# A change to a kernel

A Trainium2 kernel in Tile for eight cores. Each change is traced through the code before it is run; then its result is given, and at the end why.

## The inputs

From the reference program:

~~~python
kernel_name = 'mk_macaron_d1_jaxref_r8_0da64a'
_drawn_inputs = setup_float32
def setup_float32(seed: int=0):
    np.random.seed(seed)
    _w = jnp.asarray
    def _L0_attn_setup():
        import jax, jax.numpy as jnp
        import numpy as np
        BATCH, SEQ, D_EMBED, N_HEADS, D_HEAD = (1, 256, 128, 16, 64)
        MASK_VAL = 10000000000.0
        key = jax.random.key(0)
        ks = jax.random.split(key, 5)
        s = 1.0 / np.sqrt(D_EMBED).astype(np.float32)
        return {'x': jax.random.normal(ks[0], (BATCH, SEQ, D_EMBED), jnp.float32), 'W_Q': jax.random.normal(ks[1], (N_HEADS, D_HEAD, D_EMBED), jnp.float32) * s, 'W_K': jax.random.normal(ks[2], (N_HEADS, D_HEAD, D_EMBED), jnp.float32) * s, 'W_V': jax.random.normal(ks[3], (N_HEADS, D_HEAD, D_EMBED), jnp.float32) * s, 'W_O': jax.random.normal(ks[4], (N_HEADS, D_EMBED, D_HEAD), jnp.float32) * s}
    _L0_attn_in = _L0_attn_setup()
    def _L0_ffn_setup():
        import jax, jax.numpy as jnp
        import numpy as np
        NEG_INF = jnp.float32(-1000000000.0)
        def _router(x, Wr, br, top_k=2):
            logits = jnp.einsum('bsd,de->bse', x, Wr) + br
            _, top_idx = jax.lax.top_k(logits, top_k)
            num_experts = logits.shape[-1]
            mask = jnp.any(top_idx[..., None] == jnp.arange(num_experts), axis=-2)
            sparse_logits = jnp.where(mask, logits, NEG_INF)
            weights = jax.nn.softmax(sparse_logits, axis=-1)
            return (weights, top_idx, mask)
        key = jax.random.key(0)
        ks = jax.random.split(key, 8)
        B, S, D, E, H = (4, 256, 128, 8, 512)
        sd = 1.0 / np.sqrt(D)
        sh = 1.0 / np.sqrt(H)
        x = jax.random.normal(ks[0], (B, S, D), dtype=jnp.float32)
        Wr = jax.random.normal(ks[1], (D, E), dtype=jnp.float32) * sd
        br = jnp.zeros((E,), dtype=jnp.float32)
        W1 = jax.random.normal(ks[2], (E, D, H), dtype=jnp.float32) * sd
        b1 = jnp.zeros((E, H), dtype=jnp.float32)
        W2 = jax.random.normal(ks[3], (E, H, D), dtype=jnp.float32) * sh
        b2 = jnp.zeros((E, D), dtype=jnp.float32)
        return {'x': x, 'Wr': Wr, 'br': br, 'W1': W1, 'b1': b1, 'W2': W2, 'b2': b2}
    _L0_ffn_in = _L0_ffn_setup()
    _d = {'L0_attn_x': _L0_attn_in['x'], 'L0_attn_W_Q': _L0_attn_in['W_Q'], 'L0_attn_W_K': _L0_attn_in['W_K'], 'L0_attn_W_V': _L0_attn_in['W_V'], 'L0_attn_W_O': _L0_attn_in['W_O'], 'L0_ffn_Wr': _L0_ffn_in['Wr'], 'L0_ffn_br': _L0_ffn_in['br'], 'L0_ffn_W1': _L0_ffn_in['W1'], 'L0_ffn_b1': _L0_ffn_in['b1'], 'L0_ffn_W2': _L0_ffn_in['W2'], 'L0_ffn_b2': _L0_ffn_in['b2']}
    _x0 = _d['L0_attn_x']
    _d['L0_attn_x'] = jax.random.normal(jax.random.fold_in(jax.random.key(0), 1), (8, 512, 128), dtype=_x0.dtype)
    del _x0
    return _d
def setup_float32(seed=0):
    import zlib
    import numpy as np
    out = dict(_drawn_inputs(seed))
    spreads = {'L0_ffn_br': (0.0, 0.1), 'L0_ffn_b1': (0.0, 0.1), 'L0_ffn_b2': (0.0, 0.1)}
    factors = {}
    for name, (base, spread) in spreads.items():
        noise = np.random.default_rng([zlib.crc32(name.encode()), seed]).standard_normal(out[name].shape)
        drawn = base * np.exp(spread * noise) if base else spread * noise
        out[name] = jnp.asarray(drawn.astype(out[name].dtype))
    for name, factor in factors.items():
        out[name] = (out[name] * factor).astype(out[name].dtype)
    return out
def setup_inputs():
    return {k: jnp.asarray(v).astype(jnp.bfloat16) for k, v in setup_float32(0).items()}
~~~

## The kernel

This version passes the check below.

~~~python
import concourse.bass as bass
import concourse.tile as tile
from concourse import mybir
from concourse.replica_groups import get_cc_xor_peer_info
F32 = mybir.dt.float32
BF16 = mybir.dt.bfloat16
ACTF = mybir.ActivationFunctionType
ALU = mybir.AluOpType
AX = mybir.AxisListType
NT = 4
D = 128
E = 8
HB = 4
H = 16
EPS = 1e-5
BIG = 3.0e38
MINF = -3.0e38
ZMIN, ZMAX = 1.0e-25, 1.0e25
MANUAL = {mybir.EngineType.PE, mybir.EngineType.Activation}
def input_shard_spec():
    return {"L0_attn_x": (("core_a", "core_b", "hbm"), None, None)}
class K:
    pass
def _big(k, shape, name):
    return k.ps_big.tile(shape, F32, name=name, tag="big")
def _sm(k, shape, dtype, name):
    return k.ps_sm.tile(shape, dtype, name=name, tag="sm")
def _norm_a(k, half, x, nm):
    nc = k.nc
    P = k.work
    st = P.tile([128, 2, 6], F32, name=f"st_{nm}{half}")
    mv = P.tile([128, 2, 2], F32, name=f"mv_{nm}{half}")
    rs = P.tile([128, 2], F32, name=f"rs_{nm}{half}")
    for j in range(2):
        nc.vector.bn_stats(out=st[:, j, :], in_=x[:, 2 * half + j, :])
    for j in range(2):
        nc.vector.bn_aggr(out=mv[:, j, :], in_=st[:, j, :])
    nc.vector.tensor_scalar(out=rs[:], in0=mv[:, :, 1], scalar1=EPS, scalar2=None, op0=ALU.add)
    nc.gpsimd.tensor_tensor(out=rs[:], in0=rs[:], in1=k.mhalf[:], op=ALU.pow)
    return mv, rs
def _norm_b(k, half, x, mv, rs, hi, c1):
    for j in range(2):
        k.nc.vector.tensor_scalar(
            out=hi[:, j, :c1], in0=x[:, 2 * half + j, :c1],
            scalar1=mv[:, j, 0:1], scalar2=rs[:, j : j + 1],
            op0=ALU.subtract, op1=ALU.mult,
        )
def _transpose_half(k, src, dst, act=False, n=2):
    nc = k.nc
    pt = _sm(k, [128, n, 128], BF16, "pt")
    for j in range(n):
        nc.tensor.transpose(pt[:, j, :], src[:, j, :], k.ident[:])
    if act:
        nc.scalar.activation(out=dst, in_=pt[:], func=ACTF.Copy)
    else:
        nc.vector.tensor_copy(out=dst, in_=pt[:])
class Ffn:
    def __init__(self, k, half, x, xout, nm, dve_relu=(), pool_acc=7):
        self.pool_acc = pool_acc
        self.k, self.nc, self.half, self.x, self.xout, self.dve_relu = k, k.nc, half, x, xout, dve_relu
        self.id = f"{nm}{half}"
        self.nm = nm
        P = k.work
        self.hi, self.lg, self.rep, self.wp = k.hi1[half], k.lg[half], k.rep[half], k.wp[half]
        self.hiT = P.tile([128, 2, 128], BF16, name=f"hiT_{self.id}")
        self.ns = 1 if x.dtype == BF16 else 2
        self.xT = P.tile([128, 2 * self.ns, 128], BF16, name=f"xT_{self.id}")
        self.w = P.tile([128, 2, E], F32, name=f"w_{self.id}")
        self.acc = P.tile([128, 2, D], F32, name=f"acc_{self.id}")
        self.h = {}
        self.y = {}
        self.t = {}
        self.ready = False
    def ln_a(self):
        self.mv, self.rs = _norm_a(self.k, self.half, self.x, self.nm)
    def ln_b(self):
        _norm_b(self.k, self.half, self.x, self.mv, self.rs, self.hi, D - 1)
    def ln(self):
        self.ln_a()
        self.ln_b()
    def tr(self):
        _transpose_half(self.k, self.hi, self.hiT[:])
    def split(self):
        k, nc = self.k, self.nc
        xs = self.x[:, 2 * self.half : 2 * self.half + 2, :]
        self.xp = k.work.tile([128, 4, D], BF16, name=f"xp_{self.id}")
        nc.scalar.activation(out=self.xp[:, 0:2, :], in_=xs, func=ACTF.Copy)
        nc.gpsimd.tensor_tensor(out=self.xp[:, 2:4, :], in0=xs, in1=self.xp[:, 0:2, :], op=ALU.subtract)
    def xtr(self, act=False):
        src = self.x[:, 2 * self.half : 2 * self.half + 2, :] if self.ns == 1 else self.xp
        _transpose_half(self.k, src, self.xT[:], act, n=2 * self.ns)
    def route(self):
        k, nc, P, lg, rep = self.k, self.nc, self.k.work, self.lg, self.rep
        pl = _sm(k, [128, 2, E], F32, "pl")
        terms = [(0, k.wch), (0, k.wcl), (1, k.wch)][: self.ns + 1]
        for j in range(2):
            for i, (part, wr) in enumerate(terms):
                nc.tensor.matmul(
                    pl[:, j, :], lhsT=self.xT[:, 2 * part + j, :], rhs=wr[:], start=(i == 0), stop=(i == len(terms) - 1)
                )
        for j in range(2):
            nc.vector.scalar_tensor_tensor(
                out=lg[:, j, 0:8], in0=pl[:, j, :], scalar=self.rs[:, j : j + 1], in1=k.brb[:],
                op0=ALU.mult, op1=ALU.add,
            )
        m8 = P.tile([128, 2, 8], F32, name=f"m8_{self.id}")
        for j in range(2):
            nc.vector.max(out=m8[:, j, :], in_=lg[:, j, :])
        self.ex = P.tile([128, 2, 8], F32, name=f"ex_{self.id}")
        nc.vector.tensor_tensor(
            out=self.ex[:], in0=lg[:, :, 0:8], in1=m8[:, :, 0:1].to_broadcast([128, 2, 8]), op=ALU.subtract
        )
        nc.vector.tensor_copy(out=rep[:, :, 0:2], in_=m8[:, :, 0:2])
        lr = P.tile([128, 2, 16], F32, name=f"lr_{self.id}")
        for j in range(2):
            nc.vector.match_replace(out=lr[:, j, :], in_to_replace=rep[:, j, :], in_values=lg[:, j, :], imm_value=BIG)
        self.mk = P.tile([128, 2, 8], F32, name=f"mk_{self.id}")
        nc.vector.tensor_tensor(out=self.mk[:], in0=lr[:, :, 0:8], in1=lg[:, :, 0:8], op=ALU.not_equal)
    def gate(self):
        nc, P, ex = self.nc, self.k.work, self.ex
        nc.scalar.activation(out=ex[:], in_=ex[:], func=ACTF.Exp)
        sm = P.tile([128, 2], F32, name=f"sm_{self.id}")
        nc.vector.tensor_tensor(out=ex[:], in0=ex[:], in1=self.mk[:], op=ALU.mult)
        nc.vector.reduce_sum(out=sm[:], in_=ex[:], axis=AX.X)
        nc.vector.reciprocal(out=sm[:], in_=sm[:])
        nc.vector.scalar_tensor_tensor(
            out=self.w[:], in0=ex[:], scalar=0.5, in1=sm[:].unsqueeze(2).to_broadcast([128, 2, 8]),
            op0=ALU.mult, op1=ALU.mult,
        )
        nc.vector.tensor_copy(out=self.wp[:, :, 0:E], in_=self.w[:])
    def U(self, e):
        k, nc = self.k, self.nc
        up = _big(k, [128, HB, 256], "up")
        for hb in range(HB):
            nc.tensor.matmul(
                up[:, hb, :], lhsT=k.w1[:, e, hb, :], rhs=self.hiT[:].rearrange("p a b -> p (a b)"), start=True, stop=True
            )
        h = k.hp.tile([128, HB, 256], BF16, name="h", tag="h")
        if e in self.dve_relu:
            nc.vector.tensor_scalar(out=h[:], in0=up[:], scalar1=0.0, scalar2=None, op0=ALU.max)
        else:
            nc.scalar.activation(out=h[:], in_=up[:], func=ACTF.Relu)
        self.h[e] = h
    def Ymm(self, e):
        k, nc = self.k, self.nc
        h = self.h.pop(e)
        if e == E - 1:
            ys = [_sm(k, [128, 128], F32, f"y{j}")[:] for j in range(2)]
        else:
            y = _sm(k, [128, 2, 128], F32, "y")
            ys = [y[:, j, :] for j in range(2)]
        for j in range(2):
            for hb in range(HB):
                nc.tensor.matmul(
                    ys[j], lhsT=h[:, hb, 128 * j : 128 * (j + 1)], rhs=k.w2[:, e, hb, :],
                    start=(hb == 0), stop=(hb == HB - 1),
                )
        self.y[e] = ys if e == E - 1 else y
    def Yev(self, e):
        k, nc, acc = self.k, self.nc, self.acc
        y = self.y.pop(e)
        if e < self.pool_acc:
            t = self.t[e] = k.tp.tile([128, 2, D], F32, name="t", tag="t")
            nc.vector.tensor_tensor(
                out=t[:], in0=y[:], in1=self.w[:, :, e : e + 1].to_broadcast([128, 2, D]), op=ALU.mult
            )
            if self.ready:
                self.add(e)
            return
        for j in range(2):
            nc.vector.scalar_tensor_tensor(
                out=self.xout[j] if e == E - 1 else acc[:, j, :],
                in0=y[j] if e == E - 1 else y[:, j, :], scalar=self.w[:, j, e : e + 1], in1=acc[:, j, :],
                op0=ALU.mult, op1=ALU.add,
            )
    def add(self, e):
        self.nc.gpsimd.tensor_tensor(out=self.acc[:], in0=self.t.pop(e)[:], in1=self.acc[:], op=ALU.add)
    def Y(self, e):
        self.Ymm(e)
        self.Yev(e)
    def bias_a(self):
        self.wT = self.k.work.tile([128, 2, 128], BF16, name=f"wT_{self.id}")
        _transpose_half(self.k, self.wp, self.wT[:])
    def bias_b(self):
        nc = self.nc
        pb = _sm(self.k, [128, 2, 128], F32, "pb")
        for j in range(2):
            nc.tensor.matmul(pb[:, j, :], lhsT=self.wT[:, j, :], rhs=self.k.b2p[:], start=True, stop=True)
        nc.vector.tensor_tensor(
            out=self.acc[:], in0=pb[:], in1=self.x[:, 2 * self.half : 2 * self.half + 2, :], op=ALU.add
        )
        self.ready = True
        if 0 in self.t:
            self.add(0)
def _prep_w1(k, e):
    nc = k.nc
    pw = _sm(k, [128, 512], F32, "pw")
    nc.tensor.matmul(pw[:], lhsT=k.shear[:], rhs=k.w1r[:, e, :], start=True, stop=True)
    nc.scalar.activation(
        out=k.w1[0 : D - 1, e, :, :].rearrange("d b p -> d (b p)"), in_=pw[0 : D - 1, :], func=ACTF.Copy
    )
def _prep_attn(k, g):
    nc = k.nc
    if g < 4:
        pg = _sm(k, [128, 4, D], F32, "pg")
        for i in range(4):
            h = 4 * g + i
            nc.tensor.matmul(pg[:, i, :], lhsT=k.wq[:, h, :], rhs=k.wk[:, h, :], start=True, stop=True)
        nc.scalar.activation(out=k.gT[:, 4 * g : 4 * g + 4, :], in_=pg[:], func=ACTF.Copy)
    elif g == 4:
        pv = _sm(k, [128, 8, D], BF16, "pv")
        for j in range(8):
            nc.tensor.transpose(pv[:, j, :], k.wv[:, j, :], k.ident[:])
        nc.vector.tensor_copy(out=k.wvT[:].rearrange("p a b -> p (a b)"), in_=pv[:].rearrange("p a b -> p (a b)"))
    else:
        po = _sm(k, [128, 8, D], BF16, "po")
        for j in range(8):
            nc.tensor.transpose(po[:, j, :], k.wo[:, 2 * j : 2 * j + 2, :].rearrange("p a b -> p (a b)"), k.ident[:])
        nc.vector.tensor_copy(out=k.woT[:], in_=po[:])
class Kv:
    def __init__(self, k, half, x1, act):
        self.k, self.half, self.x1, self.act = k, half, x1, act
        self.hi = k.work.tile([128, 2, D], BF16, name=f"hi_a{half}")
    def ln_a(self):
        self.mv, self.rs = _norm_a(self.k, self.half, self.x1, "a")
    def ln_b(self):
        _norm_b(self.k, self.half, self.x1, self.mv, self.rs, self.hi, D)
    def tr(self):
        t0 = 256 * self.half
        _transpose_half(self.k, self.hi, self.k.xT[:, t0 : t0 + 256].rearrange("d (p j) -> d j p", j=2))
    def g(self, g):
        k, nc, t0 = self.k, self.k.nc, 256 * self.half
        pk = _sm(k, [128, 2, 256], F32, "pk")
        for i in range(2):
            nc.tensor.matmul(pk[:, i, :], lhsT=k.gT[:, 2 * g + i, :], rhs=k.xT[:, t0 : t0 + 256], start=True, stop=True)
        if g in self.act:
            nc.scalar.activation(out=k.kp[:, 2 * g : 2 * g + 2, t0 : t0 + 256], in_=pk[:], func=ACTF.Copy)
        else:
            nc.vector.tensor_copy(out=k.kp[:, 2 * g : 2 * g + 2, t0 : t0 + 256], in_=pk[:])
    def v(self, n):
        k, nc = self.k, self.k.nc
        tb, i = 2 * self.half + n % 2, n // 2
        pvv = _sm(k, [128, 8, 64], F32, "pvv")
        nc.tensor.matmul(
            pvv[:].rearrange("p a b -> p (a b)"), lhsT=k.xT[:, tb * 128 : (tb + 1) * 128],
            rhs=k.wvT[:, 8 * i : 8 * i + 8, :].rearrange("p a b -> p (a b)"), start=True, stop=True,
        )
        nc.vector.tensor_copy(out=k.vaug[:, tb, 8 * i : 8 * i + 8, 0:64], in_=pvv[:])
class Attn:
    def __init__(self, k, half, x1, x2):
        self.k, self.nc, self.half, self.x1, self.x2 = k, k.nc, half, x1, x2
        self.zn = k.work.tile([128, 2, H, 64], BF16, name=f"zn{half}")
        self.zT = k.work.tile([128, 8, 256], BF16, name=f"zT{half}")
        self.W = 384 if half == 0 else 896
        self.p = {}
    def _mask(self, pr):
        p, nb = self.p[pr], self.W // 128
        diag = p[:].rearrange("p h (b c) -> p h b c", c=128)[:, :, nb - 3 : nb : 2, :]
        self.nc.gpsimd.affine_select(
            out=diag, in_=diag, pattern=[[0, 2], [0, 2], [1, 128]], compare_op=ALU.is_ge,
            fill=0.0, base=0, channel_multiplier=-1,
        )
    def S(self, n):
        k, nc, half, W = self.k, self.nc, self.half, self.W
        kp, xT = k.kp, k.xT
        pr = n if half == 0 else n // 2
        if pr not in self.p:
            self.p[pr] = k.pp.tile([128, 2, W], BF16, name="p", tag=f"p{half}")
        p = self.p[pr]
        if half == 0:
            s = _big(k, [128, 2, 512], "s")
            for i in range(2):
                h = 2 * pr + i
                nc.tensor.matmul(s[:, i, 0:256], lhsT=kp[:, h, 0:128], rhs=xT[:, 0:256], start=True, stop=True)
                nc.tensor.matmul(s[:, i, 256:384], lhsT=kp[:, h, 128:256], rhs=xT[:, 128:256], start=True, stop=True)
            nc.scalar.activation(out=p[:], in_=s[:, :, 0:384], func=ACTF.Exp, scale=0.125)
            self._mask(pr)
        else:
            s = _big(k, [128, 1024], "s")
            for kb in range(3):
                nc.tensor.matmul(
                    s[:, 256 * kb : 256 * kb + 256], lhsT=kp[:, n, 128 * kb : 128 * kb + 128],
                    rhs=xT[:, 256:512], start=True, stop=True,
                )
            nc.tensor.matmul(s[:, 768:896], lhsT=kp[:, n, 384:512], rhs=xT[:, 384:512], start=True, stop=True)
            nc.scalar.activation(out=p[:, n % 2, :], in_=s[:, 0:896], func=ACTF.Exp, scale=0.125)
            if n % 2 == 1:
                self._mask(pr)
    def Z(self, pr):
        k, nc, half = self.k, self.nc, self.half
        p = self.p[pr]
        z = _sm(k, [128, 2, 2, 65], F32, "z")
        for j in range(2):
            qb = 2 * half + j
            for i in range(2):
                for kb in range(qb + 1):
                    c0 = 256 * kb + 128 * j if kb < 2 * half + 1 else 256 * kb
                    nc.tensor.matmul(
                        z[:, j, i, :], lhsT=p[:, i, c0 : c0 + 128], rhs=k.vaug[:, kb, 2 * pr + i, :],
                        start=(kb == 0), stop=(kb == qb),
                    )
        rz = k.zall[:, 2 * half : 2 * half + 2, 2 * pr : 2 * pr + 2]
        nc.vector.reciprocal(out=rz, in_=z[:, :, :, 64])
        nc.vector.tensor_tensor(
            out=self.zn[:, :, 2 * pr : 2 * pr + 2, :], in0=z[:, :, :, 0:64],
            in1=rz.unsqueeze(3).to_broadcast([128, 2, 2, 64]), op=ALU.mult,
        )
    def T(self, q):
        nc = self.nc
        pz = _sm(self.k, [128, 2, 256], BF16, "pz")
        for u in range(2):
            for j in range(2):
                hh = 4 * q + 2 * u
                nc.tensor.transpose(
                    pz[:, u, 128 * j : 128 * (j + 1)],
                    self.zn[:, j, hh : hh + 2, :].rearrange("p a b -> p (a b)"), self.k.ident[:],
                )
        nc.vector.tensor_copy(out=self.zT[:, 2 * q : 2 * q + 2, :], in_=pz[:])
    def O(self):
        nc, half = self.nc, self.half
        pa = _sm(self.k, [128, 2, D], F32, "pa")
        zTj = self.zT[:].rearrange("p i (q j) -> p i j q", j=2)
        for j in range(2):
            for i in range(8):
                nc.tensor.matmul(pa[:, j, :], lhsT=zTj[:, i, j, :], rhs=self.k.woT[:, i, :], start=(i == 0), stop=(i == 7))
        nc.vector.tensor_tensor(
            out=self.x2[:, 2 * half : 2 * half + 2, :], in0=pa[:], in1=self.x1[:, 2 * half : 2 * half + 2, :], op=ALU.add
        )
class Range:
    def __init__(self, k, flag):
        self.k, self.nc, self.flag = k, k.nc, flag
    def inside(self):
        k, nc, P = self.k, self.nc, self.k.work
        rz = k.zall[:].rearrange("p a b -> p (a b)")
        low = P.tile([128, NT * H], F32, name="low")
        self.ok = P.tile([128, NT * H], BF16, name="ok")
        nc.vector.tensor_scalar(out=low[:], in0=rz, scalar1=1.0 / ZMAX, scalar2=None, op0=ALU.is_ge)
        nc.vector.scalar_tensor_tensor(
            out=self.ok[:], in0=rz, scalar=1.0 / ZMIN, in1=low[:], op0=ALU.is_le, op1=ALU.mult
        )
    def share(self):
        self.ps = _sm(self.k, [128, NT * H], F32, "share")
        self.nc.tensor.matmul(self.ps[:], lhsT=self.k.mean128[:], rhs=self.ok[:], start=True, stop=True)
    def decide(self):
        nc, P = self.nc, self.k.work
        least = P.tile([128, 1], F32, name="least")
        nc.vector.tensor_reduce(out=least[:], in_=self.ps[:], axis=AX.X, op=ALU.min)
        self.bad = P.tile([128, 1], mybir.dt.int32, name="bad")
        nc.vector.tensor_scalar(out=self.bad[:], in0=least[:], scalar1=0.999, scalar2=None, op0=ALU.is_lt)
        nc.vector.tensor_scalar(
            out=self.flag, in0=least[:].to_broadcast([128, 2]), scalar1=0.999, scalar2=None, op0=ALU.is_lt
        )
def _redo(k, x1, x2, xo, attns):
    nc, P = k.nc, k.work
    kph = P.tile([128, 512], BF16, name="r_k")
    vh = P.tile([128, NT, 64], BF16, name="r_v")
    s = P.tile([128, 512], F32, name="r_s")
    pn = P.tile([128, 512], BF16, name="r_p")
    pT = P.tile([128, NT, 128], BF16, name="r_pT")
    m = P.tile([128, 1], F32, name="r_m")
    r = P.tile([128, 1], F32, name="r_r")
    with tc_loop(k, H) as h:
        nc.vector.tensor_copy(out=kph[:], in_=k.kp[:, bass.ds(h, 1), :].rearrange("p a b -> p (a b)"))
        nc.vector.tensor_copy(out=vh[:], in_=k.vaug[:, :, bass.ds(h, 1), 0:64].rearrange("p t a b -> p t (a b)"))
        for qb in range(NT):
            n = 128 * (qb + 1)
            ps = _big(k, [128, 512], "r_ps")
            nc.tensor.matmul(ps[:, :n], lhsT=k.xT[:, n - 128 : n], rhs=kph[:, :n], start=True, stop=True)
            nc.vector.tensor_copy(out=s[:, :n], in_=ps[:, :n])
            nc.gpsimd.affine_select(
                out=s[:, n - 128 : n], in_=s[:, n - 128 : n], pattern=[[-1, 128]], compare_op=ALU.is_ge,
                fill=-1.0e10, base=0, channel_multiplier=1,
            )
            nc.vector.reduce_max(out=m[:], in_=s[:, :n], axis=AX.X)
            nc.vector.tensor_scalar(out=m[:], in0=m[:], scalar1=-0.125, scalar2=None, op0=ALU.mult)
            nc.scalar.activation(out=s[:, :n], in_=s[:, :n], func=ACTF.Exp, scale=0.125, bias=m[:])
            nc.vector.reduce_sum(out=r[:], in_=s[:, :n], axis=AX.X)
            nc.vector.reciprocal(out=r[:], in_=r[:])
            nc.vector.tensor_scalar(out=pn[:, :n], in0=s[:, :n], scalar1=r[:], scalar2=None, op0=ALU.mult)
            pt = _sm(k, [128, NT, 128], BF16, "r_pt")
            for kb in range(qb + 1):
                nc.tensor.transpose(pt[:, kb, :], pn[:, 128 * kb : 128 * kb + 128], k.ident[:])
            nc.vector.tensor_copy(out=pT[:, 0 : qb + 1, :], in_=pt[:, 0 : qb + 1, :])
            z = _sm(k, [128, 64], F32, "r_z")
            for kb in range(qb + 1):
                nc.tensor.matmul(z[:], lhsT=pT[:, kb, :], rhs=vh[:, kb, :], start=(kb == 0), stop=(kb == qb))
            nc.vector.tensor_copy(
                out=attns[qb // 2].zn[:, qb % 2, bass.ds(h, 1), :].rearrange("p a b -> p (a b)"), in_=z[:]
            )
    fs = []
    for half in range(2):
        for q in range(4):
            attns[half].T(q)
        attns[half].O()
        f = Ffn(k, half, x2, None, "r")
        f.ln()
        f.tr()
        if f.ns == 2:
            f.split()
        f.xtr()
        f.route()
        f.gate()
        f.bias_a()
        f.bias_b()
        fs.append(f)
    w1e = P.tile([128, HB, 128], BF16, name="r_w1")
    w2e = P.tile([128, HB, 128], BF16, name="r_w2")
    we = P.tile([128, 2], F32, name="r_we")
    hh = P.tile([128, HB, 256], BF16, name="r_h")
    with tc_loop(k, E) as e:
        nc.vector.tensor_copy(out=w1e[:], in_=k.w1[:, bass.ds(e, 1), :, :].rearrange("p e b d -> p (e b) d"))
        nc.vector.tensor_copy(out=w2e[:], in_=k.w2[:, bass.ds(e, 1), :, :].rearrange("p e b d -> p (e b) d"))
        for f in fs:
            up = _big(k, [128, HB, 256], "r_up")
            for hb in range(HB):
                nc.tensor.matmul(
                    up[:, hb, :], lhsT=w1e[:, hb, :], rhs=f.hiT[:].rearrange("p a b -> p (a b)"), start=True, stop=True
                )
            nc.scalar.activation(out=hh[:], in_=up[:], func=ACTF.Relu)
            y = _sm(k, [128, 2, 128], F32, "r_y")
            for j in range(2):
                for hb in range(HB):
                    nc.tensor.matmul(
                        y[:, j, :], lhsT=hh[:, hb, 128 * j : 128 * (j + 1)], rhs=w2e[:, hb, :],
                        start=(hb == 0), stop=(hb == HB - 1),
                    )
            nc.vector.tensor_copy(out=we[:], in_=f.w[:, :, bass.ds(e, 1)].rearrange("p j e -> p (j e)"))
            for j in range(2):
                nc.vector.scalar_tensor_tensor(
                    out=f.acc[:, j, :], in0=y[:, j, :], scalar=we[:, j : j + 1], in1=f.acc[:, j, :],
                    op0=ALU.mult, op1=ALU.add,
                )
    for half in range(2):
        nc.vector.tensor_copy(out=xo[:, 2 * half : 2 * half + 2, :], in_=fs[half].acc[:])
def tc_loop(k, n):
    return k.tc.For_i(0, n)
def kernel(tc, ins, outs):
    nc = tc.nc
    out = outs[0]
    k = K()
    k.nc, k.tc = nc, tc
    x = ins["L0_attn_x"]
    WQ, WK, WV, WO = (ins["L0_attn_" + n] for n in ("W_Q", "W_K", "W_V", "W_O"))
    Wr, br = ins["L0_ffn_Wr"], ins["L0_ffn_br"]
    W1, b1, W2, b2 = (ins["L0_ffn_" + n] for n in ("W1", "b1", "W2", "b2"))
    with (
        tc.sbuf_pool(name="cst", bufs=1) as C,
        tc.sbuf_pool(name="work", bufs=1) as k.work,
        tc.sbuf_pool(name="hp", bufs=4) as k.hp,
        tc.sbuf_pool(name="pp", bufs=4) as k.pp,
        tc.sbuf_pool(name="tp", bufs=6) as k.tp,
        tc.psum_pool(name="ps_big", bufs=2) as k.ps_big,
        tc.psum_pool(name="ps_sm", bufs=4) as k.ps_sm,
    ):
        xb = C.tile([128, NT, D], BF16, name="xb")
        w1r = C.tile([128, E, 512], BF16, name="w1r")
        w1 = C.tile([128, E, HB, 128], BF16, name="w1")
        w2 = C.tile([128, E, HB, 128], BF16, name="w2")
        warm = C.tile([128, 512], BF16, name="warm")
        ident = C.tile([128, 128], BF16, name="ident")
        shear = C.tile([128, 128], BF16, name="shear")
        wr = C.tile([128, E], BF16, name="wr")
        mean128 = C.tile([128, 128], BF16, name="mean128")
        k.mean128 = mean128
        k.brb = C.tile([128, E], BF16, name="brb")
        k.wrc = C.tile([128, E], F32, name="wrc")
        k.wch = C.tile([128, E], BF16, name="wch")
        k.wcl = C.tile([128, E], BF16, name="wcl")
        b2p = C.tile([128, D], BF16, name="b2p")
        vaug = C.tile([128, NT, H, 65], BF16, name="vaug")
        wq = C.tile([64, H, D], BF16, name="wq")
        wk = C.tile([64, H, D], BF16, name="wk")
        wv = C.tile([128, 8, D], BF16, name="wv")
        wo = C.tile([128, H, 64], BF16, name="wo")
        k.mhalf = C.tile([128, 2], F32, name="mhalf")
        k.hi1 = [C.tile([128, 2, D], BF16, name=f"hi1_{i}") for i in range(2)]
        k.lg = [C.tile([128, 2, 16], F32, name=f"lg{i}") for i in range(2)]
        k.rep = [C.tile([128, 2, 8], F32, name=f"rep{i}") for i in range(2)]
        k.wp = [C.tile([128, 2, 128], BF16, name=f"wp{i}") for i in range(2)]
        k.w1r, k.w1, k.w2, k.ident, k.shear = w1r, w1, w2, ident, shear
        k.b2p, k.vaug, k.wq, k.wk, k.wv, k.wo = b2p, vaug, wq, wk, wv, wo
        def load_x(eng, half):
            eng.dma_start(
                out=xb[:, 2 * half : 2 * half + 2, :],
                in_=x[0, 256 * half : 256 * (half + 1), :].rearrange("(p j) d -> p j d", j=2),
            )
        def load_w1(a, b):
            nc.sync.dma_start(out=w1r[:, a:b, :], in_=W1[a:b, :, :].rearrange("e d h -> d e h"))
        def load_w2(a, b):
            nc.sync.dma_start(out=w2[:, a:b, :, :], in_=W2[a:b, :, :].rearrange("e (b p) d -> p e b d", p=128))
        x1 = C.tile([128, NT, D], F32, name="x1")
        x2 = C.tile([128, NT, D], F32, name="x2")
        xo = C.tile([128, 2, D], BF16, name="xo")
        xof = C.tile([128, 2 * D + 2], BF16, name="xof")
        xor_ = C.tile([128, NT, D], BF16, name="xor")
        got = C.tile([128, 8, 2 * D], BF16, name="got")
        gotf = C.tile([128, 8, 2 * D + 2], BF16, name="gotf")
        gotr = C.tile([128, 8, NT * D], BF16, name="gotr")
        k.gT = C.tile([128, H, D], BF16, name="gT")
        k.wvT = C.tile([128, H, 64], BF16, name="wvT")
        k.woT = C.tile([128, 8, D], BF16, name="woT")
        k.kp = C.tile([128, H, 512], BF16, name="kp")
        k.xT = C.tile([128, 512], BF16, name="xT")
        k.zall = C.tile([128, NT, H], F32, name="zall")
        f1a, f1b = (Ffn(k, i, xb, [x1[:, 2 * i + j, :] for j in range(2)], "f", pool_acc=7 - 2 * i) for i in range(2))
        kva = Kv(k, 0, x1, range(8))
        kvb = Kv(k, 1, x1, range(3))
        aa, ab = (Attn(k, i, x1, x2) for i in range(2))
        f2a = Ffn(k, 0, x2, [xo[:, j, :] for j in range(2)], "g", dve_relu=())
        f2b = Ffn(k, 1, x2, [xof[:, D * j : D * (j + 1)] for j in range(2)], "g", pool_acc=4)
        def consts():
            pc = _sm(k, [128, E], F32, "pc")
            nc.tensor.matmul(pc[:], lhsT=mean128[:], rhs=wr[:], start=True, stop=True)
            nc.vector.tensor_tensor(out=k.wrc[:], in0=wr[:], in1=pc[:], op=ALU.subtract)
            nc.vector.tensor_copy(out=k.wch[:], in_=k.wrc[:])
            nc.vector.tensor_tensor(out=k.wcl[:], in0=k.wrc[:], in1=k.wch[:], op=ALU.subtract)
        def late_consts():
            nc.gpsimd.memset(b2p[:], 0.0)
            nc.gpsimd.dma_start(out=b2p[0:E, :], in_=b2[:, :])
            nc.gpsimd.memset(vaug[:, :, :, 64:65], 1.0)
        with tc.manual_schedule(engines={mybir.EngineType.DVE, mybir.EngineType.Pool, mybir.EngineType.SP, mybir.EngineType.Activation}):
            nc.vector.memset(warm[:], 0.0)
            load_x(nc.sync, 0)
            load_w1(0, 1)
            load_x(nc.scalar, 1)
            nc.scalar.dma_start(out=w1[D - 1 : D, :, :, :].rearrange("o e b p -> o e (b p)"), in_=b1[:, :].unsqueeze(0))
            load_w1(1, 3)
            load_w2(0, 1)
            load_w1(3, 5)
            load_w2(1, 3)
            load_w1(5, 8)
            load_w2(3, 5)
            load_w2(5, 8)
            nc.sync.dma_start(out=wq[:], in_=WQ[:, :, :].rearrange("a h e -> h a e"))
            nc.sync.dma_start(out=wk[:], in_=WK[:, :, :].rearrange("a h e -> h a e"))
            nc.sync.dma_start(out=wv[:], in_=WV[:, :, :].rearrange("(a b) h e -> (b h) a e", b=2))
            nc.sync.dma_start(out=wo[:], in_=WO[:, :, :].rearrange("a e h -> e a h"))
            nc.gpsimd.memset(ident[:], 1.0)
            nc.gpsimd.affine_select(
                out=ident[:], in_=ident[:], pattern=[[-1, 128]], compare_op=ALU.is_equal,
                fill=0.0, base=0, channel_multiplier=1,
            )
            nc.gpsimd.affine_select(
                out=shear[:], in_=ident[:], pattern=[[0, 128]], compare_op=ALU.not_equal,
                fill=-1.0, base=-127, channel_multiplier=1,
            )
            nc.gpsimd.memset(k.mhalf[:], -0.5)
            nc.gpsimd.dma_start(out=wr[:], in_=Wr[:, :])
            nc.gpsimd.dma_start(out=k.brb[:], in_=br[:].unsqueeze(0).to_broadcast([128, E]))
            nc.vector.memset(mean128[:], 1.0 / D)
            for i in range(2):
                nc.vector.memset(k.hi1[i][:, :, D - 1 : D], 1.0)
                nc.vector.memset(k.lg[i][:, :, 8:16], MINF)
                nc.vector.memset(k.rep[i][:], MINF)
                nc.vector.memset(k.wp[i][:], 0.0)
            f1a.ln_a()
            late_consts()
            f1a.ln_b()
        with tc.manual_schedule(engines=MANUAL):
            wps = _sm(k, [128, 512], F32, "wps")
            for _ in range(8):
                nc.tensor.matmul(wps[:], lhsT=warm[:, 0:128], rhs=warm[:], start=True, stop=True)
            f1a.xtr()
            _prep_w1(k, 0)
            f1a.tr()
            _prep_w1(k, 1)
            f1a.U(0)
            _prep_w1(k, 2)
            f1a.U(1)
            consts()
            _prep_w1(k, 3)
            f1a.route()
            f1a.gate()
            f1a.U(2)
            f1a.Y(0)
            f1b.ln()
            for e in range(3, 7):
                _prep_w1(k, e + 1)
                f1a.U(e)
                f1a.Ymm(e - 2)
                if e == 3:
                    f1a.bias_a()
                if e == 4:
                    f1a.bias_b()
                    f1a.add(1)
                f1a.Yev(e - 2)
                if e == 3:
                    f1b.xtr()
                if e == 4:
                    f1b.tr()
                if e == 5:
                    f1b.route()
                if e == 6:
                    f1b.gate()
            f1a.U(7)
            f1a.Y(5)
            f1b.U(0)
            f1a.Y(6)
            f1b.U(1)
            f1a.Y(7)
            kva.ln_a()
            kva.ln_b()
            f1b.bias_a()
            for e in range(2, 8):
                f1b.U(e)
                if e == 3:
                    f1b.bias_b()
                f1b.Y(e - 2)
                _prep_attn(k, e - 2)
                if e == 4:
                    kva.tr()
                if e == 6:
                    kva.g(0)
                if e == 7:
                    kva.g(1)
        with tc.manual_schedule(engines=MANUAL | {mybir.EngineType.DVE, mybir.EngineType.Pool}):
            rng = Range(k, xof[:, 2 * D :])
            f1b.Y(6)
            kva.g(2)
            f1b.Y(7)
            kvb.ln_a()
            aa.S(0)
            kva.v(0)
            kva.g(3)
            aa.S(1)
            kva.v(1)
            kvb.ln_b()
            kva.g(4)
            aa.S(2)
            kva.g(5)
            aa.Z(0)
            kva.v(2)
            aa.S(3)
            kva.g(6)
            kvb.tr()
            aa.Z(1)
            kva.v(3)
            aa.S(4)
            kva.g(7)
            aa.Z(2)
            kvb.g(0)
            aa.S(5)
            aa.T(0)
            aa.Z(3)
            kvb.v(0)
            aa.S(6)
            kvb.g(1)
            aa.Z(4)
            kvb.v(1)
            aa.S(7)
            aa.T(1)
            kvb.g(2)
            aa.Z(5)
            ab.S(0)
            kvb.g(3)
            aa.Z(6)
            ab.S(1)
            aa.T(2)
            aa.Z(7)
            kvb.g(4)
            ab.S(2)
            aa.T(3)
            ab.S(3)
            aa.O()
            f2a.ln_a()
            f2a.split()
            ab.Z(0)
            kvb.g(5)
            ab.S(4)
            kvb.v(2)
            f2a.ln_b()
            ab.S(5)
            ab.Z(1)
            f2a.xtr()
            ab.S(6)
            f2a.tr()
            kvb.v(3)
            ab.S(7)
            f2a.route()
            f2a.U(0)
            ab.Z(2)
            kvb.g(6)
            ab.S(8)
            ab.T(0)
            f2a.gate()
            f2a.U(1)
            ab.S(9)
            ab.Z(3)
            f2a.Y(0)
            kvb.g(7)
            ab.S(10)
            f2a.bias_a()
            f2a.U(2)
            ab.S(11)
            f2a.bias_b()
            f2a.Y(1)
            ab.Z(4)
            ab.T(1)
            ab.S(12)
            f2a.U(3)
            ab.S(13)
            ab.Z(5)
            ab.S(14)
            f2a.Y(2)
            ab.S(15)
            ab.Z(6)
            ab.T(2)
            f2a.U(4)
            ab.Z(7)
            f2a.Y(3)
            ab.T(3)
            rng.inside()
            ab.O()
            f2b.ln_a()
            f2b.split()
            f2a.U(5)
            f2a.Ymm(4)
            rng.share()
            f2a.Yev(4)
            f2a.U(6)
            f2a.Y(5)
            f2a.U(7)
            f2a.Ymm(6)
            f2b.ln_b()
            f2b.tr()
            f2b.xtr(act=True)
            f2a.Yev(6)
            f2a.Ymm(7)
            f2b.U(0)
            f2b.route()
            f2b.gate()
            f2b.U(1)
            f2a.Yev(7)
            f2b.Ymm(0)
            f2b.U(2)
            f2b.bias_a()
            f2b.Yev(0)
            f2b.U(3)
            f2b.Ymm(1)
            f2b.bias_b()
            f2b.Yev(1)
            rng.decide()
            for e in range(4, 8):
                f2b.U(e)
                f2b.Y(e - 2)
            f2b.Y(6)
            f2b.Y(7)
            flag = nc.values_load(rng.bad[0:1, 0:1], min_val=0, max_val=1)
        def rows(half, a, b):
            return out[a:b, 256 * half : 256 * half + 256, :].rearrange("r (p j) d -> p r (j d)", j=2)
        pid = nc.partition_id(engines=[mybir.EngineType.SP])
        anyr = k.work.tile([128, 1], mybir.dt.int32, name="anyr")
        with tc.collective(
            replica_groups=[list(range(8))], shared_outs=[got[:], gotf[:], gotr[:]], sems=3
        ) as cc:
            def send(n, dst, src):
                for arm in tc.SwitchCoreId([mybir.EngineType.Pool], n=128):
                    r = arm.logical % 8
                    base = arm.logical - r
                    def to0(q):
                        return get_cc_xor_peer_info(base + q, q, node_id_4=arm.node_id_4)
                    if r == 0:
                        if n == 0:
                            cc.wait_entry_barrier(synchronizes=[got[:], gotf[:], gotr[:]])
                        cc.wait_inc(
                            cc.sems[n], sum(bin(to0(q).peer_dma_mask).count("1") for q in range(1, 8)), acquire=[dst[:]]
                        )
                        if n == 1:
                            nc.gpsimd.tensor_copy(out=dst[:, 0, 2 * D :], in_=xof[:, 2 * D :])
                            m = 1
                            while m < 8:
                                nc.gpsimd.tensor_tensor(
                                    out=dst[:, 0 : 8 : 2 * m, 2 * D :], in0=dst[:, 0 : 8 : 2 * m, 2 * D :],
                                    in1=dst[:, m : 8 : 2 * m, 2 * D :], op=ALU.add,
                                )
                                m *= 2
                            nc.gpsimd.tensor_copy(out=anyr[:], in_=dst[:, 0, 2 * D : 2 * D + 1])
                    else:
                        to = to0(r)
                        cc.remote_dma(
                            dst[:, r, :], src, remote_sem=cc.sems[n], pid=to.peer_pid,
                            routing_id=to.peer_routing_id, dma_engine_mask=to.peer_dma_mask,
                        )
            send(0, got, xo[:].rearrange("p j d -> p (j d)"))
            with tc.If(pid == 0):
                nc.sync.dma_start(out=rows(0, 0, 1), in_=xo[:].rearrange("p j d -> p (j d)").unsqueeze(1))
                nc.sync.dma_start(out=rows(0, 1, 8), in_=got[:, 1:8, :])
            send(1, gotf, xof[:])
            nc.gpsimd.tensor_copy(out=xor_[:, 0:2, :], in_=xo[:])
            nc.gpsimd.tensor_copy(out=xor_[:, 2:4, :].rearrange("p j d -> p (j d)"), in_=xof[:, 0 : 2 * D])
            with tc.If(flag > 0):
                _redo(k, x1, x2, xor_, (aa, ab))
            send(2, gotr, xor_[:].rearrange("p t d -> p (t d)"))
            with tc.If(pid == 0):
                nc.sync.dma_start(out=rows(1, 0, 1), in_=xof[:, 0 : 2 * D].unsqueeze(1))
                nc.sync.dma_start(out=rows(1, 1, 8), in_=gotf[:, 1:8, 0 : 2 * D])
                again = nc.values_load(anyr[0:1, 0:1], engines=[mybir.EngineType.SP], min_val=0, max_val=8)
                with tc.If(again > 0):
                    for half in range(2):
                        cols = slice(2 * D * half, 2 * D * (half + 1))
                        nc.sync.dma_start(out=rows(half, 1, 8), in_=gotr[:, 1:8, cols])
                        nc.sync.dma_start(
                            out=rows(half, 0, 1), in_=xor_[:, 2 * half : 2 * half + 2, :].rearrange("p j d -> p (j d)").unsqueeze(1)
                        )
~~~

## The check

Each version is built for the chip and then run in the instruction-level simulator with its race detector on. The run must end, and the outputs must be finite and agree with the reference within bounds. A version can fail by a data race, a semaphore race, a deadlock, NaN or inf, wrong values, a read of memory that it has not written, or a refusal by the build. The simulator fills memory that was never written with NaN and refuses most reads of bytes that still belong to an earlier tile. Tile gives a tile its slot at its first write; tiles of one tag take their slots in the order in which the code first writes them, while other ready work may be reordered; a deadlock over slots is found when the kernel is built.

## Change 1, to the kernel above

~~~diff
--- before.py
+++ after.py
@@ -55,8 +55,8 @@
     else:
         nc.vector.tensor_copy(out=dst, in_=pt[:])
 class Ffn:
-    def __init__(self, k, half, x, xout, nm, dve_relu=(), pool_acc=7):
-        self.pool_acc = pool_acc
+    def __init__(self, k, half, x, xout, nm, dve_relu=(), pool_acc=7, split_last=False):
+        self.pool_acc, self.split_last = pool_acc, split_last
         self.k, self.nc, self.half, self.x, self.xout, self.dve_relu = k, k.nc, half, x, xout, dve_relu
         self.id = f"{nm}{half}"
         self.nm = nm
@@ -144,7 +144,7 @@
     def Ymm(self, e):
         k, nc = self.k, self.nc
         h = self.h.pop(e)
-        if e == E - 1:
+        if e == E - 1 and self.split_last:
             ys = [_sm(k, [128, 128], F32, f"y{j}")[:] for j in range(2)]
         else:
             y = _sm(k, [128, 2, 128], F32, "y")
@@ -155,14 +155,15 @@
                     ys[j], lhsT=h[:, hb, 128 * j : 128 * (j + 1)], rhs=k.w2[:, e, hb, :],
                     start=(hb == 0), stop=(hb == HB - 1),
                 )
-        self.y[e] = ys if e == E - 1 else y
+        self.y[e] = y[:] if e < self.pool_acc else ys
     def Yev(self, e):
         k, nc, acc = self.k, self.nc, self.acc
-        y = self.y.pop(e)
+        ys = self.y.pop(e)
         if e < self.pool_acc:
+            y = ys
             t = self.t[e] = k.tp.tile([128, 2, D], F32, name="t", tag="t")
             nc.vector.tensor_tensor(
-                out=t[:], in0=y[:], in1=self.w[:, :, e : e + 1].to_broadcast([128, 2, D]), op=ALU.mult
+                out=t[:], in0=y, in1=self.w[:, :, e : e + 1].to_broadcast([128, 2, D]), op=ALU.mult
             )
             if self.ready:
                 self.add(e)
@@ -170,7 +171,7 @@
         for j in range(2):
             nc.vector.scalar_tensor_tensor(
                 out=self.xout[j] if e == E - 1 else acc[:, j, :],
-                in0=y[j] if e == E - 1 else y[:, j, :], scalar=self.w[:, j, e : e + 1], in1=acc[:, j, :],
+                in0=ys[j], scalar=self.w[:, j, e : e + 1], in1=acc[:, j, :],
                 op0=ALU.mult, op1=ALU.add,
             )
     def add(self, e):
@@ -484,8 +485,8 @@
                 out=xb[:, 2 * half : 2 * half + 2, :],
                 in_=x[0, 256 * half : 256 * (half + 1), :].rearrange("(p j) d -> p j d", j=2),
             )
-        def load_w1(a, b):
-            nc.sync.dma_start(out=w1r[:, a:b, :], in_=W1[a:b, :, :].rearrange("e d h -> d e h"))
+        def load_w1(a, b, eng=nc.sync):
+            eng.dma_start(out=w1r[:, a:b, :], in_=W1[a:b, :, :].rearrange("e d h -> d e h"))
         def load_w2(a, b):
             nc.sync.dma_start(out=w2[:, a:b, :, :], in_=W2[a:b, :, :].rearrange("e (b p) d -> p e b d", p=128))
         x1 = C.tile([128, NT, D], F32, name="x1")
@@ -507,7 +508,7 @@
         kvb = Kv(k, 1, x1, range(3))
         aa, ab = (Attn(k, i, x1, x2) for i in range(2))
         f2a = Ffn(k, 0, x2, [xo[:, j, :] for j in range(2)], "g", dve_relu=())
-        f2b = Ffn(k, 1, x2, [xof[:, D * j : D * (j + 1)] for j in range(2)], "g", pool_acc=4)
+        f2b = Ffn(k, 1, x2, [xof[:, D * j : D * (j + 1)] for j in range(2)], "g", pool_acc=4, split_last=True)
         def consts():
             pc = _sm(k, [128, E], F32, "pc")
             nc.tensor.matmul(pc[:], lhsT=mean128[:], rhs=wr[:], start=True, stop=True)
@@ -515,15 +516,17 @@
             nc.vector.tensor_copy(out=k.wch[:], in_=k.wrc[:])
             nc.vector.tensor_tensor(out=k.wcl[:], in0=k.wrc[:], in1=k.wch[:], op=ALU.subtract)
         def late_consts():
-            nc.gpsimd.memset(b2p[:], 0.0)
-            nc.gpsimd.dma_start(out=b2p[0:E, :], in_=b2[:, :])
             nc.gpsimd.memset(vaug[:, :, :, 64:65], 1.0)
         with tc.manual_schedule(engines={mybir.EngineType.DVE, mybir.EngineType.Pool, mybir.EngineType.SP, mybir.EngineType.Activation}):
             nc.vector.memset(warm[:], 0.0)
             load_x(nc.sync, 0)
-            load_w1(0, 1)
-            load_x(nc.scalar, 1)
+            load_w1(0, 1, nc.scalar)
+            load_x(nc.sync, 1)
+            nc.sync.dma_start(out=wr[:], in_=Wr[:, :])
+            nc.sync.dma_start(out=k.brb[:], in_=br[:].unsqueeze(0).to_broadcast([128, E]))
             nc.scalar.dma_start(out=w1[D - 1 : D, :, :, :].rearrange("o e b p -> o e (b p)"), in_=b1[:, :].unsqueeze(0))
+            nc.vector.memset(b2p[:], 0.0)
+            nc.scalar.dma_start(out=b2p[0:E, :], in_=b2[:, :])
             load_w1(1, 3)
             load_w2(0, 1)
             load_w1(3, 5)
@@ -545,8 +548,6 @@
                 fill=-1.0, base=-127, channel_multiplier=1,
             )
             nc.gpsimd.memset(k.mhalf[:], -0.5)
-            nc.gpsimd.dma_start(out=wr[:], in_=Wr[:, :])
-            nc.gpsimd.dma_start(out=k.brb[:], in_=br[:].unsqueeze(0).to_broadcast([128, E]))
             nc.vector.memset(mean128[:], 1.0 / D)
             for i in range(2):
                 nc.vector.memset(k.hi1[i][:, :, D - 1 : D], 1.0)
@@ -554,6 +555,7 @@
                 nc.vector.memset(k.rep[i][:], MINF)
                 nc.vector.memset(k.wp[i][:], 0.0)
             f1a.ln_a()
+            f1b.ln_a()
             late_consts()
             f1a.ln_b()
         with tc.manual_schedule(engines=MANUAL):
@@ -573,7 +575,7 @@
             f1a.gate()
             f1a.U(2)
             f1a.Y(0)
-            f1b.ln()
+            f1b.ln_b()
             for e in range(3, 7):
                 _prep_w1(k, e + 1)
                 f1a.U(e)
@@ -628,8 +630,8 @@
             kva.g(4)
             aa.S(2)
             kva.g(5)
+            kva.v(2)
             aa.Z(0)
-            kva.v(2)
             aa.S(3)
             kva.g(6)
             kvb.tr()
@@ -659,6 +661,7 @@
             aa.Z(7)
             kvb.g(4)
             ab.S(2)
+            kvb.v(2)
             aa.T(3)
             ab.S(3)
             aa.O()
@@ -667,14 +670,13 @@
             ab.Z(0)
             kvb.g(5)
             ab.S(4)
-            kvb.v(2)
             f2a.ln_b()
             ab.S(5)
             ab.Z(1)
+            kvb.v(3)
+            f2a.tr()
+            ab.S(6)
             f2a.xtr()
-            ab.S(6)
-            f2a.tr()
-            kvb.v(3)
             ab.S(7)
             f2a.route()
             f2a.U(0)
@@ -697,7 +699,6 @@
             ab.Z(4)
             ab.T(1)
             ab.S(12)
-            f2a.U(3)
             ab.S(13)
             ab.Z(5)
             ab.S(14)
@@ -705,41 +706,45 @@
             ab.S(15)
             ab.Z(6)
             ab.T(2)
+            f2a.U(3)
+            ab.Z(7)
             f2a.U(4)
-            ab.Z(7)
-            f2a.Y(3)
             ab.T(3)
             rng.inside()
             ab.O()
             f2b.ln_a()
             f2b.split()
             f2a.U(5)
+            f2a.Ymm(3)
+            rng.share()
+            f2a.Yev(3)
+            rng.decide()
+            f2a.U(6)
             f2a.Ymm(4)
-            rng.share()
+            f2a.U(7)
+            f2b.ln_b()
             f2a.Yev(4)
-            f2a.U(6)
-            f2a.Y(5)
-            f2a.U(7)
-            f2a.Ymm(6)
-            f2b.ln_b()
+            f2a.Ymm(5)
             f2b.tr()
             f2b.xtr(act=True)
+            f2a.Yev(5)
+            f2a.Ymm(6)
+            f2b.U(0)
+            f2b.route()
             f2a.Yev(6)
             f2a.Ymm(7)
-            f2b.U(0)
-            f2b.route()
             f2b.gate()
             f2b.U(1)
             f2a.Yev(7)
             f2b.Ymm(0)
             f2b.U(2)
+            f2b.Ymm(1)
+            f2b.Yev(0)
             f2b.bias_a()
-            f2b.Yev(0)
             f2b.U(3)
-            f2b.Ymm(1)
+            f2b.Yev(1)
             f2b.bias_b()
-            f2b.Yev(1)
-            rng.decide()
+            f2b.add(1)
             for e in range(4, 8):
                 f2b.U(e)
                 f2b.Y(e - 2)
~~~

### Trace

1. The diff, hunk by hunk.
 - `Ffn.__init__`: a new attribute `split_last`, default False.
 - `Ymm`: expert 7 takes two `sm` tiles only with `split_last`; `self.y[e]` now holds an AP or a list.
 - `Yev`: reads `y` (AP) or `ys[j]`.
 - `load_w1`: an `eng` argument. `f2b` gets `split_last=True`.
 - `late_consts` and the first block: the `b2p` memset goes to VectorE and its DMA to ScalarE's queue; `wr` and `brb` go from GpSimd's queue to SP's; x half 1 goes to SP, w1r expert 0 to ScalarE's queue.
 - `f1b.ln_a()` moves into the first block; `f1b.ln()` becomes `f1b.ln_b()`.
 - Last block: `kva.v(2)`, `kvb.v(2)`, `kvb.v(3)`, `f2a.tr/xtr`, `f2a.U(3..7)`, `Ymm/Yev(3..7)`, `rng.decide` and f2b's start are reordered; `f2b.add(1)` is added. Tags touched: `sm` (4 slots), `big` (2), `h` (4), `t` (6).

2. `Ymm` and `Yev`, types by hand. For e=0 in f1a, `y = _sm(k, [128, 2, 128], F32, "y")`; 0 < 7, so `y[:]` is stored and `tensor_tensor` takes `in0=y`, an AP of [128,2,128]. For f1b e=5 with pool_acc 5, `ys`, two slices of [128,128], is stored and `in0=ys[j]` matches. For f2b e=7 the name `y` is never bound; does the conditional touch it? `y[:] if e < self.pool_acc else ys` evaluates only `ys`, since 7 < 4 is false. All forms have legal shapes.

3. Expert 7 in one tile for f1a, f1b and f2a. The tile is 1 KiB per partition, one bank. Does the second `start` spoil the first group? The j loop is outside the hb loop: j=0 runs hb 0..3 to its end, then j=1 starts. The Trainium skill's PSUM page says `first_mm` clears bits over the bank and not data; j=0 adds nothing afterwards, so its sums stand. Could VectorE read j=0 while TensorE writes j=1 in that bank? All eight matmuls are traced before either `scalar_tensor_tensor`, and Tile orders same-bank accesses of two engines within a tensor. No collision remains.

4. `b2p`. `nc.vector.memset(b2p[:], 0.0)` writes 128 rows, then `nc.scalar.dma_start(out=b2p[0:E, :], ...)` overwrites rows 0..7. Two engines write the same bytes, so is the order kept? Both go through the same tile in code order, so Tile's WAW tracking makes the DMA wait on the memset. The memset sits second on VectorE's order behind `warm` and waits for nothing, hence no cycle through ScalarE's queue. The reader `rhs=self.k.b2p[:]` in `bias_b` comes later and depends on both.

5. `wr`, `brb`, x and w1r loads. Inputs are cast to bfloat16 in `setup_inputs`, and `wr`, `brb`, `b2p`, `w1r`, `xb` are BF16. The skill's DMA page reserves casting and accumulating for GpSimd; none occurs here, so SP and ScalarE queues are legal. `brb` repeats its source (a broadcast), which that page allows. `wr` is read by `consts()` through matmul and VectorE, `brb` by `route`; both follow the loads, and Tile supplies the waits. The default `eng=nc.sync` is bound after `nc = tc.nc`.

6. `f1b.ln_a()` in the first block. VectorE order becomes f1a statistics, f1b statistics, `f1a.ln_b`. f1b's `bn_stats` waits for SP's second x load, which waits for nothing on VectorE. GpSimd's `pow` reads `k.mhalf`, set by `nc.gpsimd.memset(k.mhalf[:], -0.5)` earlier in the block. `self.mv, self.rs` are bound before `f1b.ln_b()` uses them and before `route` reads `self.rs`. `hi1[1]` column 127 is set in the same block, ahead of `f1b.tr()`. This only delays `f1a.ln_b` a little.

7. Value projections. v(n) writes tb = 2*half + n%2, heads 8*(n//2) onward. `kva.v(2)` gives tb 0, heads 8..15, still before `aa.Z(4)`, the first reader of head 8; `kva.v(3)` also precedes that. `kvb.v(2)` now comes after `ab.S(2)`, long after `kvb.tr()`. `kvb.v(3)` falls before `ab.S(6)`, while `ab.Z(4)` follows `f2a.Y(1)`. Every vaug block has its writer first.

8. `f2a.tr()` before `xtr()`. `ln_b` fills `hi` before `tr`; `split` fills `xp` before `xtr`; `route` comes after `xtr`, `U(0)` after both. Their tiles `hiT` and `xT` are distinct, so the swap is harmless.

9. f2a's experts: is each one done once? U runs 0,1,2 then 3,4,5,6,7; Ymm and Yev run 0,1,2 then 3,4,5,6,7. `h` slots: at U(5) live are 3,4,5; Ymm(3) frees 3; U(6) gives 4,5,6; Ymm(4); U(7) gives 5,6,7; Ymm(5) and Ymm(6) leave 7; f2b.U(0) makes two. The later peak in f2b is h2,h3,h4 at U(4), and the loop's Y frees one per trip. Three at most, under four.

10. `sm` slots under the fixed queue orders. Write order in the tail: y3, share, y4, y5, pt (tr), pt (xtr), y6, pl, y7, f2b y0, y1, pt (bias), pb, y2. Readers: Yev(3) and `decide` precede Ymm(4); Yev(4) precedes Ymm(5). At xtr live are y5 and up to two pt, three tiles. Yev(5) precedes Ymm(6); at `route` y6 and pl are live; Yev(6) precedes Ymm(7); Yev(7) precedes f2b.Ymm(0). Then y0,y1, Yev(0), pt with y1, Yev(1), pb. Since each freeing reader lies earlier in code than the write needing its slot, and PE, VectorE, ScalarE and GpSimd all keep code order, no wait cycle forms. `big` alternates matmul and ScalarE read within each U.

11. f2b's accumulation. `Yev(0)` and `Yev(1)` both run with `ready` False, leaving t[0] and t[1]. `bias_b` writes `acc`, sets ready and calls `add(0)`. Is expert 1 dropped or added twice? `f2b.add(1)` pops t[1] exactly once; later `Yev(2)` and `Yev(3)` add themselves. Two held `t` tiles fit six slots. The weights come from `gate()`, ahead of Yev(0), and `wp` for `bias_a` as well. Experts 4..7 then chain on VectorE through `acc`, ordered behind GpSimd's adds by the tracked dependency.

12. `rng.decide()` earlier. It needs `self.ps`, written by `share` just above; `share` needs `ok` from `inside`, which follows `ab.Z(7)`, so `zall` is complete. `bad` and `xof[:, 2*D:]` are written once, well before `values_load` and the sends. f2b's outputs use columns 0..255 only, so the flag survives.

13. Weighing. Removed GpSimd DMAs carried no manual waits, the collective's code and semaphore counts are untouched, and no buffer grows. The riskiest access is f2b's deferred `t[1]`, closed by `f2b.add(1)` after `bias_b`; next is the shared-bank expert 7, closed by finishing j=0 before j=1 starts. With no fault found on any path, the forecast is that the version passes.

Verdict before the run: it passes the check (chance of passing: 93 in 100).

### Result

The version passed the check.

## Why change 1 passed

A near version deadlocked:

~~~text
concourse.bass_interp.DeadlockException: Deadlock detected!
Tile pl_1543 (needed by I-1544, InstMatmult from kernel.py::98) is waiting for a slot of tag 'sm' of pool 'ps_sm' (bufs=4); all of that tag's slots are held by share_1481, y0_1526, y1_1527, y_1517.
If the tiles on a line above must be live at the same time, raise bufs= for their tag or give some of them another tag.
Core 0, ins I-1545, InstMatmult from kernel.py::98 deadlocked waiting for instruction I-1544, InstMatmult from kernel.py::98 to start in instruction I-1545
Core 0, ins I-1546, InstMatmult from kernel.py::98 deadlocked waiting for instruction I-1545, InstMatmult from kernel.py::98 to start in instruction I-1546
[cut]
~~~

From that version to this one (the hunks that bear on the fault; 13 others are left out):

~~~diff
--- before.py
+++ after.py
@@ -56,6 +56,6 @@
         nc.vector.tensor_copy(out=dst, in_=pt[:])
 class Ffn:
-    def __init__(self, k, half, x, xout, nm, dve_relu=(), pool_acc=7):
-        self.pool_acc = pool_acc
+    def __init__(self, k, half, x, xout, nm, dve_relu=(), pool_acc=7, split_last=False):
+        self.pool_acc, self.split_last = pool_acc, split_last
         self.k, self.nc, self.half, self.x, self.xout, self.dve_relu = k, k.nc, half, x, xout, dve_relu
         self.id = f"{nm}{half}"
@@ -145,5 +145,5 @@
         k, nc = self.k, self.nc
         h = self.h.pop(e)
-        if e == E - 1:
+        if e == E - 1 and self.split_last:
             ys = [_sm(k, [128, 128], F32, f"y{j}")[:] for j in range(2)]
         else:
@@ -715,19 +715,23 @@
             f2b.ln_a()
             f2b.split()
+            f2a.U(5)
+            f2a.Ymm(3)
+            rng.share()
+            f2a.Yev(3)
+            rng.decide()
+            f2a.U(6)
             f2a.Ymm(4)
-            f2a.U(6)
-            rng.share()
+            f2a.U(7)
+            f2b.ln_b()
             f2a.Yev(4)
             f2a.Ymm(5)
-            f2a.U(7)
-            f2b.ln_b()
             f2b.tr()
+            f2b.xtr(act=True)
             f2a.Yev(5)
-            f2b.xtr(act=True)
             f2a.Ymm(6)
-            f2a.Ymm(7)
             f2b.U(0)
             f2b.route()
             f2a.Yev(6)
+            f2a.Ymm(7)
             f2b.gate()
             f2b.U(1)
@@ -735,11 +739,11 @@
             f2b.Ymm(0)
             f2b.U(2)
+            f2b.Ymm(1)
+            f2b.Yev(0)
             f2b.bias_a()
-            f2b.Yev(0)
             f2b.U(3)
-            f2b.Ymm(1)
+            f2b.Yev(1)
             f2b.bias_b()
-            f2b.Yev(1)
-            rng.decide()
+            f2b.add(1)
             for e in range(4, 8):
                 f2b.U(e)
~~~

The place where the near version stopped is the `sm` tag, four slots, at `f2b.route()`, whose `pl` tile needs one. The near version had all four held: the share tile, since `rng.decide()` came only after `f2b.Yev(1)`; expert 6's `y`, since `f2a.Yev(6)` stood after `f2b.route()`; and two tiles for expert 7, since `f2a.Ymm(7)` stood before `route` and `Ymm` split whenever `e == E - 1`. The message names just these: `share_1481`, `y0_1526`, `y1_1527`, `y_1517`. In the fixed VectorE order `Yev(6)` follows the reads of `pl` in `route`, so the slot it would free never comes.

This version undoes the parts of share and of expert 7; `f2a.Yev(6)` still stands after `f2b.route()`. `rng.decide()` follows `f2a.Yev(3)`, `f2a.Ymm(7)` follows `f2a.Yev(6)`, and `e == E - 1 and self.split_last` gives f2a a single tile. At `pl` only `y6` need still be held. Any one of the three would likely have sufficed; not run.

The earlier passing kernel also kept share until late and split expert 7, but `f2a.Yev(6)` preceded `f2a.Ymm(7)`: share, y0, y1 and `pl` filled exactly four.

The deciding rule comes from the message: a tile waits while all four slots of its tag are held.

On a chip. No chip run of this version is shown, and a pass in the simulator leaves that open.

The trace in hindsight. The forecast was right. Step 10 decided it: it lists the `sm` writes in order and sets `Yev(6)` before `Ymm(7)` and `decide` before `Ymm(4)`, which is what the near version lacked. Recounted: y5 and at most two pt at `xtr`, y6 and `pl` at `route`; both are under four. Step 13 ranks the deferred `t[1]` as riskiest and expert 7's shared bank next, and does not list the `sm` slots, while the near run broke over them. The pass settles, for the simulator, the moved loads, `f2b.add(1)` and expert 7 in one bank. No step rests on left-out lines.

To carry over. When evictions are moved under fixed engine orders, list every live tile of the shared PSUM tag at each new first write, and check that the reader freeing a slot precedes, on its engine, whatever depends on that write. A small tile held for a late decision and an accumulator split over two tiles both count.
